# A change to a kernel

A Trainium2 kernel in raw Bass. Each change is traced through the code before it is run; then its result is given, and at the end why.

## The inputs

From the reference program:

~~~python
kernel_name = 'mk_gnn_resnorm_d1_gnn_r8_304728'
_drawn_inputs = setup_inputs
def setup_inputs(seed: int=0):
    np.random.seed(seed)
    _w = jnp.asarray
    def _rec_inputs():
        import jax
        import jax.numpy as jnp
        _gk = jax.random.key(seed)
        x = -0.000202 + 1 * jax.random.normal(jax.random.fold_in(_gk, 1), (12500, 64), jnp.float32)
        src = jax.random.randint(jax.random.fold_in(_gk, 2), (400000,), 0, 12500, jnp.int32)
        dst = jax.random.randint(jax.random.fold_in(_gk, 3), (400000,), 0, 12500, jnp.int32)
        _o = jnp.argsort(dst, stable=True)
        src = src[_o]
        dst = dst[_o]
        edge_attr_16 = 0.000196303 + 1.00016 * jax.random.normal(jax.random.fold_in(_gk, 11), (400000, 16), jnp.float32)
        return (x, src, dst, edge_attr_16)
    x, src, dst, edge_attr_16 = _rec_inputs()
    def _L0_gnn_setup():
        import jax, jax.numpy as jnp
        import numpy as np
        N_NODES = 12500
        N_EDGES = 200000
        HIDDEN = 64
        EDGE_DIM = 16
        key = jax.random.key(seed)
        ks = jax.random.split(key, 9)
        x = jax.random.normal(ks[0], (N_NODES, HIDDEN), dtype=jnp.float32)
        edge_index = jax.random.randint(ks[1], (2, N_EDGES), 0, N_NODES, dtype=jnp.int32)
        edge_attr = jax.random.normal(ks[2], (N_EDGES, EDGE_DIM), dtype=jnp.float32)
        s1 = 1.0 / np.sqrt(HIDDEN * 2 + EDGE_DIM)
        s2 = 1.0 / np.sqrt(HIDDEN)
        s3 = 1.0 / np.sqrt(HIDDEN * 2)
        W1 = jax.random.uniform(ks[3], (HIDDEN * 2 + EDGE_DIM, HIDDEN), jnp.float32, -s1, s1)
        b1 = jax.random.uniform(ks[4], (HIDDEN,), jnp.float32, -s1, s1)
        W2 = jax.random.uniform(ks[5], (HIDDEN, HIDDEN), jnp.float32, -s2, s2)
        b2 = jax.random.uniform(ks[6], (HIDDEN,), jnp.float32, -s2, s2)
        W3 = jax.random.uniform(ks[7], (HIDDEN * 2, HIDDEN), jnp.float32, -s3, s3)
        b3 = jax.random.uniform(ks[8], (HIDDEN,), jnp.float32, -s3, s3)
        return {'x': x, 'edge_index': edge_index, 'edge_attr': edge_attr, 'W1': W1, 'b1': b1, 'W2': W2, 'b2': b2, 'W3': W3, 'b3': b3}
    _L0_gnn_all = _L0_gnn_setup()
    _L0_gnn_in = {k: v for k, v in _L0_gnn_all.items() if k in ('W1', 'b1', 'W2', 'b2', 'W3', 'b3')}
    del _L0_gnn_all
    return {'x': x, 'src': src, 'dst': dst, 'edge_attr_16': edge_attr_16, 'L0_gnn_W1': _L0_gnn_in['W1'], 'L0_gnn_b1': _L0_gnn_in['b1'], 'L0_gnn_W2': _L0_gnn_in['W2'], 'L0_gnn_b2': _L0_gnn_in['b2'], 'L0_gnn_W3': _L0_gnn_in['W3'], 'L0_gnn_b3': _L0_gnn_in['b3']}
def setup_inputs(seed=0):
    import zlib
    import numpy as np
    out = dict(_drawn_inputs(seed))
    spreads = {}
    factors = {}
    for name, (base, spread) in spreads.items():
        noise = np.random.default_rng([zlib.crc32(name.encode()), seed]).standard_normal(out[name].shape)
        drawn = base * np.exp(spread * noise) if base else spread * noise
        out[name] = jnp.asarray(drawn.astype(out[name].dtype))
    for name, factor in factors.items():
        out[name] = (out[name] * factor).astype(out[name].dtype)
    return out
~~~

## The kernel

This version passes the check below. Parts that the changes do not touch are left out, as marked.

~~~python
import concourse.bass as bass
import concourse.mybir as mybir
from contextlib import ExitStack
def gnn_layer(nc, x, src, dst, edge_attr, W1, b1, W2, b2, W3, b3, out):
    F32, I32, F32R = mybir.dt.float32, mybir.dt.int32, mybir.dt.float32r
    ALU, ACT, AX = mybir.AluOpType, mybir.ActivationFunctionType, mybir.AxisListType
    P = 128
    N, H = x.shape
    E, D = edge_attr.shape
    T = 8
    HT = T // 2
    G = P * T
    FULL = E // G
    TT = (E - FULL * G) // P
    assert 0 < TT < T and E == FULL * G + TT * P and 2 * H == P and T * D == P
    NG = FULL + 1
# ... lines 17 to 22 stand in the diff
    N0 = (NT - 1) * P
    NREM = N - N0
    EPS = 1e-5
    C = HT * P
    B = 24
    BODIES = FULL // B
    S = 12
    CH = 8
    RING = 3
    NW = 6
    LEAD = 4
    CHUNKS = FULL // CH
    assert B % S == 0 and B == CH * RING and B % NW == 0 and FULL - CHUNKS * CH < CH - 1 and FULL > BODIES * B
    LT = B * G * N // (E * P)
    LN = LT * P
    PER_GROUP = LN // B
# ... lines 39 to 83 stand in the diff
            return ctx.enter_context(nc.sbuf_tensor(name, shape, dt))
        def pb(name, banks=()):
            return ctx.enter_context(nc.psum_tensor(name, [P, *banks, C], F32))
        def sem(name):
            return ctx.enter_context(nc.semaphore(name))
        node_d = nc.dram_tensor("node_terms", [NPAD, 2 * H], F32, kind="Internal").ap()
        sums = sb("sums", [P, NPAD])
        parts = sb("parts", [P, PARTS, NT, H], F32R)
        edge_in = sb("edge_in", [P, S, T, P])
        src_i = sb("src_i", [P, RING, CH, T], I32)
# ... lines 94 to 99 left out
        ident = sb("ident", [P, P])
        iota = sb("iota", [P, P])
        ones = sb("ones", [P, P])
# ... lines 103 to 108 left out
        w3a = sb("w3a", [P, H])
# ... lines 110 to 121 left out
        flags_i = sb("flags_i", [2, 1], I32)
        tail_dst = sb("tail_dst", [P, TT], I32)
        tail_ends = sb("tail_ends", [P, 2, TT])
        ends = sb("ends", [P, Q + 1])
# ... lines 126 to 137 stand in the diff
        msg = sb("msg", [P, HT, 2, H])
        beyond = sb("beyond", [P, 4, T])
        every = sb("every", [P, H])
        pair = sb("pair", [P, 2, 2, H])
        lot_T = sb("lot_T", [P, LN])
        y = sb("y", [P, T, H])
        term = sb("term", [P, T, H])
# ... lines 145 to 148 left out
        done_mark = sb("done_mark", [1, 1])
        in_ps = pb("in_ps", (2,))
# ... lines 151 to 160 stand in the diff
        s_w = sem("weights_loaded")
        s_chk = sem("check_step")
# ... lines 163 to 172 left out
        s_src = [sem(f"src_loaded{q}") for q in range(RING)]
        s_dst = [sem(f"dst_loaded{q}") for q in range(RING)]
        s_ea = [sem(f"ea_loaded{q}") for q in range(RING)]
# ... lines 176 to 179 left out
        s_xg = [sem(f"x_gathered{s}") for s in range(S)]
# ... lines 181 to 196 left out
        s_added = sem("window_added")
        s_find = sem("find_step")
        s_diag = sem("key_diag_made")
        s_keys = sem("keys_spread")
        s_rowsT = sem("rows_T_made")
        s_round = sem("round_done")
        s_picked = sem("rows_picked")
        s_row = sem("picked_tile_made")
# ... lines 205 to 227 left out
        lots, final = Lot("lot"), Lot("final")
        s_sums = sem("sums_complete")
        block = ctx.enter_context(nc.Block())
        ANY = 2
# ... lines 232 to 255 left out
        def done(k, v):
            return k * B + (v + 1)
        def ring(v):
            return v // CH % RING, v % CH
        def loaded(k, v):
            return k * 16 + 16 * (v // B + 1)
        @block.sync
        def _(sp):
# ... lines 264 to 302 left out
            def load_window(g, w):
                at = sp.value_load(base_i[0:1, bass.ds(g, 1)], min_val=0, max_val=LASTW)
# ... lines 305 to 347 left out
            with sp.Else():
                for q in range(RING):
                    sp.wait_ge(s_src[q], 16)
# ... lines 351 to 353 left out
                def load_any(g):
                    sp.dma_start(src_i[:, 0, 0, :], src_v[g]).then_inc(a_load, 16)
# ... lines 356 to 363 left out
                sp.dma_start(src_i[:, 0, 0, 0:TT], src_t).then_inc(a_load, 16)
# ... lines 365 to 368 left out
            first = LOTS * LT
            sp.dma_start(y[:, 0:LAST_T - 1, :], x[first * P:N0, :].rearrange("(k p) f -> p k f", p=P)).then_inc(final.x, 16)
            sp.dma_start(y[0:NREM, LAST_T - 1, :], x[N0:N, :]).then_inc(final.x, 16)
            sp.dma_start(term[:, :, :], node_v[:, first:NT, H:2 * H]).then_inc(final.term, 16)
            sp.wait_ge(final.norm, 1)
            sp.dma_start(out[first * P:N0, :].rearrange("(k p) f -> p k f", p=P), y[:, 0:LAST_T - 1, :]).then_inc(final.out, 16)
            sp.dma_start(out[N0:N, :], y[0:NREM, LAST_T - 1, :]).then_inc(final.out, 16)
            sp.wait_ge(final.out, 32)
        @block.gpsimd
        def _(pool):
            nc.gpsimd.memset(ident[:], 0.0).then_inc(s_ident, 1)
            pool.wait_ge(s_ident, 1)
            nc.gpsimd.affine_select(out=ident[:], in_=ident[:], compare_op=ALU.not_equal, fill=1.0, base=0,
                                    pattern=[[-1, P]], channel_multiplier=1).then_inc(s_ident, 1)
            nc.gpsimd.iota(iota[:], pattern=[[1, P]], base=0, channel_multiplier=0,
# ... lines 384 to 390 stand in the diff
            def gather(indices, to_slot, tiles, arrived):
                for t in range(tiles):
                    pool.indirect_dma_start(
                        out=edge_in[:, to_slot, t, XS], out_offset=None, in_=x[:, :],
                        in_offset=bass.IndirectOffsetOnAxis(ap=indices[:, t:t + 1], axis=0),
                    ).then_inc(arrived, 16)
            def fill(k, v, tiles):
                q, column_of = ring(v)
                if column_of == 0:
                    pool.wait_ge(s_src[q], loaded(k, v))
                    pool.nop(nofuse=True)
                gather(src_i[:, q, column_of, :], v % S, tiles, s_xg[v % S])
            for g in range(S):
# ... lines 404 to 406 left out
            with pool.If(general == 0):
                def refill(k, v, tiles):
# ... lines 409 to 419 stand in the diff
                gather(src_i[:, ring(FULL)[0], FULL % CH, :], FULL % S, TT, s_xg[FULL % S])
            with pool.Else():
                def gather_both(tiles):
                    gather(src_i[:, 0, 0, :], SRC, tiles, a_gath[SRC])
# ... lines 424 to 431 left out
        def _(act):
# ... lines 433 to 436 left out
            for a in range(2):
                half = slice(a * H, a * H + H)
# ... lines 439 to 451 left out
            nc.scalar.copy(sums[:, NPAD // 2:NPAD], zero_col[:, :].to_broadcast([P, NPAD - NPAD // 2])).then_inc(s_clear, 1)
            def place_ea(k, v, tail=False):
                q, column_of = ring(v)
                act.wait_ge(s_ea[q], loaded(k, v))
                if tail:
                    act.wait_ge(s_tail_ea, 16)
                nc.scalar.copy(edge_in[:, v % S, :, EA],
                               ea[:, q, column_of, :].rearrange("p (t d) -> p t d", d=D)).then_inc(s_eac, 1)
            def copy_inputs(k, v):
                act.wait_ge(s_in_T, done(k, v))
                nc.scalar.copy(in_T[:, :, :], in_ps[:, :, :]).then_inc(s_in_c, 1)
            def first_silu(k, v):
                act.wait_ge(s_z1, done(k, v))
                nc.scalar.activation(h_T[:, :], z1_ps[:, :], ACT.Silu, bias=b1_col[:, :]).then_inc(s_h, 1)
            def second_silu(k, v):
                act.wait_ge(s_biased, done(k, v))
                nc.scalar.activation(z2_ps[:, :], z2_ps[:, :], ACT.Silu, bias=zero_col[:, :]).then_inc(s_msg, 1)
            act.wait_ge(s_flag, 1)
            general = act.value_load(flags_i[0:1, 0:1], min_val=0, max_val=1)
            late = act.value_load(flags_i[1:2, 0:1], min_val=0, max_val=1)
# ... lines 472 to 492 stand in the diff
                if with_lot and u == LOT_STD:
                    deviation(lots, k - 1, LT)
            def redo(first):
                with act.Fori(0, LOTS) as b:
                    act.wait_ge(s_sums, 1)
                    read_lot(b + first, b)
                    update(lots, b + first, LT)
                    deviation(lots, b + first, LT)
            with act.If(general == 0):
                for g in range(LEAD):
                    place_ea(0, g)
                copy_inputs(0, 0)
# ... lines 505 to 517 stand in the diff
                def any_group(g, loaded_to, tiles):
                    act.wait_ge(a_load, loaded_to)
                    nc.scalar.copy(edge_in[:, SRC, 0:tiles, EA],
# ... lines 521 to 533 left out
        def _(dve):
# ... lines 535 to 543 left out
            nc.vector.memset(w_node[:, :, :, :], 0.0)
            nc.vector.memset(b_node[:, :, :], 0.0)
# ... lines 546 to 552 stand in the diff
            nc.vector.tensor_reduce(lo[:, :], dst_g[:, :, :], AX.X, ALU.min)
            step_of(nc.vector.tensor_scalar(base_g[:, :], dst_g[:, :, 0], float(LASTW), None, ALU.min))
            dve.wait_ge(s_ident, 2)
            for q in range(Q):
                last = nc.vector.tensor_scalar(base_diag[:, q, :], ident[:, :], base_g[:, q:q + 1], None, ALU.mult)
            step_of(last)
            dve.wait_ge(s_const, 4)
            nc.vector.tensor_copy(agg_ps[:, IOTA], iota[:, OH])
# ... lines 561 to 590 left out
            for n, (a, b) in enumerate(BANKS):
                first, second = (parts[:, i, a:b, :] for i in range(PARTS))
# ... lines 593 to 606 left out
            def prepare(k, v, tail=False):
                q, column_of = ring(v)
                dve.wait_ge(s_dst[q], loaded(k, v))
                if tail:
                    dve.wait_ge(s_tail_dst, 16 * 2)
                nc.vector.tensor_scalar(dst_rel[:, v % 2, :], dst_i[:, q, column_of, :], base_bc[:, bass.ds(k * B + v, 1)], None,
                                        ALU.subtract).then_inc(s_rel, 1)
                dve.wait_ge(s_rel, done(k, v))
                nc.vector.tensor_scalar(beyond[:, v % 4, :], dst_rel[:, v % 2, :], dst_rel[:, v % 2, 0:1], None, ALU.is_gt)
                nc.vector.tensor_tensor(
                    edge_in[:, v % S, :, OH], agg_ps[:, IOTA].unsqueeze(1).to_broadcast([P, T, WIN]),
                    dst_rel[:, v % 2, :].unsqueeze(2).to_broadcast([P, T, WIN]), ALU.is_equal).then_inc(s_oh, 1)
# ... lines 619 to 622 left out
            def add_bias(k, v):
                dve.wait_ge(s_z2, done(k, v))
                z2 = z2_ps[:, :].rearrange("p (k f) -> p k f", f=H)
                nc.vector.tensor_add(z2, z2, b2_rep[:, :].unsqueeze(1).to_broadcast([P, T, H])).then_inc(s_biased, 1)
            def pair_messages(k, v, tail=False):
                dve.wait_ge(s_msg, done(k, v))
                if tail:
                    for tile in range(TT, T):
                        at = tile % HT * P + tile // HT * H
                        ins = nc.vector.memset(z2_ps[:, at:at + H], 0.0)
                    ins.then_inc(s_cut, 1)
                    dve.wait_ge(s_cut, 1)
                nc.vector.tensor_reduce(every[:, :], z2_ps[:, :].rearrange("p (k f) -> p f k", f=H),
                                        AX.X, ALU.add).then_inc(s_every, 1)
                dve.wait_ge(s_every, done(k, v))
                messages = z2_ps[:, :].rearrange("p (c a f) -> p c a f", a=2, f=H)
                nc.vector.tensor_mul(messages, messages,
                                     beyond[:, v % 4, :].rearrange("p (a c) -> p c a", a=2).unsqueeze(3).to_broadcast([P, HT, 2, H])
                                     ).then_inc(s_masked, 1)
                dve.wait_ge(s_masked, done(k, v))
                nc.vector.tensor_reduce(pair[:, v % 2, 1, :], z2_ps[:, :].rearrange("p (k f) -> p f k", f=H),
                                        AX.X, ALU.add).then_inc(s_other, 1)
                dve.wait_ge(s_other, done(k, v))
                nc.vector.tensor_sub(pair[:, v % 2, 0, :], every[:, :], pair[:, v % 2, 1, :]).then_inc(s_pair, 1)
            def add_messages(k, v):
                at = window_start(k * B + v)
# ... lines 649 to 708 stand in the diff
                nc.vector.tensor_add(y[:, 0:m, :], y[:, 0:m, :], term[:, 0:m, :]).then_inc(of.res, 1)
                dve.wait_ge(of.res, n + 1)
                nc.vector.tensor_reduce(total[:, 0:m], y[:, 0:m, :], AX.X, ALU.add).then_inc(of.tot, 1)
            def squares(of, n, m):
                dve.wait_ge(of.tot, n + 1)
                nc.vector.scalar_tensor_tensor(out=y[:, 0:m, :], in0=total[:, 0:m].unsqueeze(2).to_broadcast([P, m, H]),
                                               scalar=-1.0 / H, in1=y[:, 0:m, :], op0=ALU.mult, op1=ALU.add).then_inc(of.cen, 1)
                dve.wait_ge(of.cen, n + 1)
                nc.vector.tensor_mul(term[:, 0:m, :], y[:, 0:m, :], y[:, 0:m, :]).then_inc(of.sq, 1)
            def variance(of, n, m):
                dve.wait_ge(of.sq, n + 1)
                nc.vector.tensor_reduce(var[:, 0:m], term[:, 0:m, :], AX.X, ALU.add).then_inc(of.sqr, 1)
                dve.wait_ge(of.sqr, n + 1)
                nc.vector.tensor_scalar(var[:, 0:m], var[:, 0:m], 1.0 / H, EPS, ALU.mult, ALU.add).then_inc(of.var, 1)
            def normalise(of, n, m):
                dve.wait_ge(of.std, n + 1)
                nc.vector.reciprocal(rstd[:, 0:m], rstd[:, 0:m]).then_inc(of.rstd, 1)
# ... lines 726 to 739 stand in the diff
                    squares(lots, k - 1, LT)
                if with_lot and u == LOT_SQ + 1:
# ... lines 742 to 759 stand in the diff
                    normalise(lots, b + first, LT)
            with dve.If(general == 0):
                for g in range(LEAD):
# ... lines 763 to 779 stand in the diff
                with dve.If(late == 1):
                    redo(LOTS)
            with dve.Else():
                any_tiles = edge_in[:, ANY, :, :]
                def any_group(g, loaded_to, tiles):
# ... lines 785 to 795 left out
                    with dve.Fori(0, NT) as k:
                        dve.wait_ge(a_rel, g * (NT + 1) + k + 1)
                        nc.vector.tensor_tensor(
                            any_tiles, iota[:, :].unsqueeze(1).to_broadcast([P, T, P]),
                            dst_rel[:, 0, :].unsqueeze(2).to_broadcast([P, T, P]), ALU.is_equal).then_inc(a_oh, 1)
                        dve.wait_ge(a_oh, g * NT + k + 1)
                        nc.vector.tensor_scalar(dst_rel[:, 0, :], dst_rel[:, 0, :], float(-P), None,
                                                ALU.add).then_inc(a_rel, 1)
                        dve.wait_ge(a_agg, g * NT + k + 1)
                        window = sums[H:P, bass.ds(k * P, P)]
                        nc.vector.tensor_add(window, window, agg_ps[H:P, 0:P]).then_inc(a_added, 1)
                for s in range(S):
                    dve.wait_ge(s_xg[s], 16 * tiles_of(s))
                nc.vector.memset(edge_in[:, SRC:DST + 1, :, :], 0.0).then_inc(a_clear, 1)
                with dve.Fori(0, FULL) as g:
                    any_group(g, g * 48 + 48, T)
                any_group(FULL, FULL * 48 + 48, TT)
# ... lines 813 to 819 stand in the diff
            normalise(final, 0, LAST_T)
        @block.tensor
        def _(pe):
            pe.wait_ge(s_ident, 2)
            pe.wait_ge(s_chk, 2)
            nc.tensor.matmul(z1_ps[:, 0:Q * P], ones[:, :], base_diag[:, :, :].rearrange("p q c -> p (q c)"),
                             start=True, stop=True).then_inc(s_base, 1)
            pe.wait_ge(s_chk, 9 + 3 * (Q + 1))
            nc.tensor.transpose(z2_ps[0:2, 0:P], outside[:, :], ident[:, :]).then_inc(s_out_T, 1)
            pe.wait_ge(s_x, 16 * 2)
            pe.wait_ge(s_w, 16 * n_weights)
            for n in range(len(BANKS) + 1):
                if n < len(BANKS):
# ... lines 833 to 835 left out
                    for j in range((b - a) // 2):
                        last = nc.tensor.transpose(in_ps[:, n % 2, j * P:(j + 1) * P],
                                                   xs[:, a + 2 * j:a + 2 * j + 2, :].rearrange("p k f -> p (k f)"), ident[:, :])
                    last.then_inc(s_xT, 1)
                if n:
# ... lines 841 to 844 left out
                    for j in range((b - a) // 2):
                        last = nc.tensor.matmul(pick_ps[(n - 1) % 2][:, j * 2 * P:(j + 1) * 2 * P],
                                                in_T[:, (n - 1) % 2, j * P:(j + 1) * P],
                                                w_node[:, :, :, :].rearrange("p a b f -> p (a b f)"), start=True, stop=True)
                    last.then_inc(s_node, 1)
            pe.wait_ge(s_nodec, len(BANKS))
            pe.wait_ge(s_flag, 1)
            def transpose_tiles(s):
                for t in range(T):
                    last = nc.tensor.transpose(in_ps[:, t // HT, t % HT * P:(t % HT + 1) * P],
                                               edge_in[:, s, t, :], ident[:, :])
                return last
            def transpose_inputs(k, v):
# ... lines 858 to 866 stand in the diff
                pe.wait_ge(s_in_c, done(k, v))
                nc.tensor.matmul(z1_ps[0:H, :], w_in[:, v % NW, :], in_T[:, 0, :], start=True, stop=True)
                nc.tensor.matmul(z1_ps[H:P, :], w_in[:, v % NW, :], in_T[:, 1, :], start=True, stop=True).then_inc(s_z1, 1)
            def by_edges():
                for c in range(HT):
                    last = nc.tensor.matmul(z2_ps[:, c * P:(c + 1) * P], h_T[:, c * P:(c + 1) * P], w2_bd[:, :],
                                            start=True, stop=True)
                return last
# ... lines 875 to 884 stand in the diff
                for i, tile in ((0, 0), (1, TT - 1 if tail else T - 1)):
# ... lines 886 to 953 stand in the diff
                def any_group(g, gathered):
                    pe.wait_ge(a_eac, g + 1)
                    for ends, w in ((SRC, w_in[:, 0, :]), (DST, w_dst[:, :])):
# ... lines 957 to 959 left out
                        for half in range(2):
                            last = nc.tensor.matmul(z1_ps[half * H:(half + 1) * H, :], w, in_T[:, half, :],
                                                    start=(ends == SRC), stop=(ends == DST))
                    last.then_inc(a_z1, 1)
# ... lines 964 to 967 left out
                    with pe.Fori(0, NT) as k:
                        pe.wait_ge(a_oh, g * NT + k + 1)
                        for t in range(T):
                            last = nc.tensor.matmul(agg_ps[H:P, 0:P], msg[:, t % HT, t // HT, :], edge_in[:, ANY, t, :],
                                                    start=(t == 0), stop=(t == T - 1))
                        last.then_inc(a_agg, 1)
                with pe.Fori(0, FULL) as g:
                    any_group(g, g * (16 * T) + 16 * T)
# ... lines 976 to 982 stand in the diff
    import concourse.bacc as _bacc
    from concourse import mybir as _mybir
# ... lines 985 to 987 left out
    for name in _INS:
        a = _np.ascontiguousarray(inputs[name])
        arrays[f"in_{name}_dram"] = a
        args.append(nc.dram_tensor(f"in_{name}_dram", a.shape, _mybir.dt.from_np(a.dtype), kind="ExternalInput").ap())
# ... lines 992 to 995 left out
~~~

## The check

Each version is built for the chip and then run in the instruction-level simulator with its race detector on. The run must end, and the outputs must be finite and agree with the reference within bounds. A version can fail by a data race, a semaphore race, a deadlock, NaN or inf, wrong values, a read of memory that it has not written, or a refusal by the build. The simulator fills memory that was never written with NaN and refuses most reads of bytes that still belong to an earlier tile.

## Change 1, to the kernel above

~~~diff
--- before.py
+++ after.py
@@ -17,6 +17,7 @@
     WIN = P - H - D
     LASTW = N - WIN
     IOTA, KEYS = slice(WIN, 2 * WIN), slice(2 * WIN, 2 * WIN + P)
+    UPD = slice(KEYS.stop, HT * P)
     OH, XS, EA = slice(0, WIN), slice(WIN, WIN + H), slice(WIN + H, P)
     NT = -(-N // P)
     NPAD = NT * P
@@ -39,45 +40,57 @@
     LOTS = BODIES - 1
     LAST_T = NT - LOTS * LT
     SETTLED = 4
-    LOT_READ, LOT_SUM, LOT_ZC, LOT_SILU, LOT_MEAN, LOT_SQ, LOT_STD, LOT_NORM, LOT_STORE = 8, 9, 10, 11, 12, 13, 14, 15, 17
-    assert LN % B == 0 and LAST_T == T and LT < T and SETTLED <= LOT_READ
+    LOT_READ, LOT_SUM, LOT_SILU, LOT_MEAN, LOT_SQ, LOT_STD, LOT_NORM, LOT_STORE = 8, (9, 10), 11, 12, 13, 14, 15, 17
+    LH = LT // 2
+    assert LN % B == 0 and LT % 2 == 0 and LAST_T == T and LT < T and SETTLED <= LOT_READ
     QF = FULL // P
     QR = FULL - QF * P
     Q = QF + 1
     PER_BODY = 21
     PICKED = T - 1
     PARTS = 2
-    HOTS = 3
+    ROW_SETS, HOTS = 3, 4
     HB = C // H
     ROUNDS = 2
+    PICK_BANKS = 3
     PLACES = ROUNDS * HB
     SETS = -(-NT // PLACES)
-    PLACE_MASK = P * (PLACES - 1)
     PIECES = [(r, c) for r in range(ROUNDS) for c in range(SETS) if c * PLACES + r * HB < NT]
     NP = len(PIECES)
-    assert P * PLACES * (1 << (SETS - 1).bit_length()) > NPAD and PER_BODY % HOTS == 0
+    FIRST = 3
+    ROW_MASK, PLACE_SHIFT = P - 1, (PLACES - 1).bit_length()
+    PLACE_MASK = P * (PLACES - 1)
+    SET_MASK = P * ((1 << (SETS - 1).bit_length()) - 1)
+    assert 1 << PLACE_SHIFT == PLACES and (SET_MASK + P) * PLACES > NPAD and SETS * P <= 1024
     def spot(piece):
-        return piece * B // (PER_BODY * NP)
-    KEY_MASK = sum(P * PLACES << i for i in range((SETS - 1).bit_length())) + P - 1
-    BEGUN = [spot(i * NP) for i in range(PER_BODY)]
-    HALF = [spot(i * NP + sum(r == 0 for r, _ in PIECES) - 1) for i in range(PER_BODY)]
-    ENDED = [spot(i * NP + NP - 1) for i in range(PER_BODY)]
-    TARGET = [e + 4 for e in ENDED]
-    assert len(set(BEGUN)) == len(set(t % B for t in TARGET)) == PER_BODY and max(TARGET) < B + S
-    FIRST_PICK, BODY_OF = min(TARGET), {t % B: i for i, t in enumerate(TARGET)}
+        return FIRST + piece * B // (PER_BODY * NP)
+    def ended(n, r):
+        return n * NP + max(j for j, (of, _) in enumerate(PIECES) if of == r)
+    PICKS = 0
+    while spot(ended(PICKS, ROUNDS - 1)) + LEAD + 1 < FULL:
+        PICKS += 1
+    BEGUN = [spot(n * NP) for n in range(PICKS)]
+    TARGET = [spot(ended(n, ROUNDS - 1)) + LEAD + 1 for n in range(PICKS)]
+    PICK_OF = {g: n for n, g in enumerate(TARGET)}
+    assert len(set(BEGUN)) == len(PICK_OF) == PICKS and all(e - NP * (ROW_SETS - 1) < n * NP for n in range(PICKS)
+                                                            for e in [ended(n, ROUNDS - 1)])
+    KEYS_IN, ROWS_IN, DIAG_IN = ({b - back: n for n, b in enumerate(BEGUN)} for back in (2, 2, 3))
+    HALF_STEP = PER_BODY * NP // (2 * B)
+    def read_in(n, r):
+        e = ended(n, r)
+        return spot(e) - (e < HALF_STEP or spot(e - HALF_STEP) < spot(e))
+    READ_IN = {}
+    for n in range(PICKS):
+        for r in range(ROUNDS):
+            READ_IN.setdefault(read_in(n, r), []).append((n, r))
     def picked(g):
-        i = BODY_OF.get(g % B)
-        return i is not None and 0 <= (g - TARGET[i]) // B < BODIES
+        return g in PICK_OF
     def tiles_of(g):
         return TT if g == FULL else T - picked(g)
     def rows_landed(k, v):
         def upto(g):
             return sum(tiles_of(h) for h in range(g % S, g + 1, S))
-        if isinstance(k, int):
-            return 16 * upto(k * B + v)
-        each = upto(2 * B + v) - upto(B + v)
-        assert all(upto(q * B + v) == upto(B + v) + (q - 1) * each for q in range(1, BODIES) if q * B + v < FULL)
-        return k * (16 * each) + 16 * (upto(B + v) - each)
+        return 16 * upto(k * B + v)
     ctx = ExitStack()
     with ctx:
         def sb(name, shape, dt=F32):
@@ -126,12 +139,13 @@
         ends_all = sb("ends_all", [P, 1])
         key_of = sb("key_of", [P, SETS])
         place_of = sb("place_of", [P, PLACES])
-        find_i = sb("find_i", [P, 2], I32)
-        find = sb("find", [P, 2])
-        key_diag = sb("key_diag", [P, P])
+        find_i = sb("find_i", [P, 3, CH], I32)
+        find = sb("find", [P, 2, CH])
+        ones_r = sb("ones_r", [P, P], F32R)
+        key_diag = sb("key_diag", [P, P], F32R)
         hot_place = [sb("hot_place0", [P, HOTS, HB]), sb("hot_place1", [P, HOTS, HB], I32)]
         kept = sb("kept", [P, HB, H])
-        rows_T = sb("rows_T", [P, HOTS, SETS, P], F32R)
+        rows_T = sb("rows_T", [P, ROW_SETS, SETS, P], F32R)
         dst_rel = sb("dst_rel", [P, 2, T])
         in_T = sb("in_T", [P, 2, C])
         h_T = sb("h_T", [P, C])
@@ -151,10 +165,10 @@
         z1_ps = pb("z1_ps")
         z2_ps = pb("z2_ps")
         agg_ps = pb("agg_ps")
-        pick_ps = [pb("pick_ps0"), pb("pick_ps1")]
-        upd_ps = pb("upd_ps")
+        pick_ps = [pb(f"pick_ps{i}") for i in range(PICK_BANKS)]
         s_zeroed = sem("zeroed")
         s_ident = sem("ident_made")
+        s_ones = sem("ones_made")
         s_const = sem("iotas_made")
         s_dst_g = sem("dst_g_loaded")
         s_x = sem("x_loaded")
@@ -384,7 +398,7 @@
                            allow_small_or_imprecise_dtypes=True).then_inc(s_const, 1)
             nc.gpsimd.iota(early[:], pattern=[[P * PER_GROUP, Q]], base=-PER_GROUP * SETTLED, channel_multiplier=PER_GROUP,
                            allow_small_or_imprecise_dtypes=True).then_inc(s_const, 1)
-            nc.gpsimd.iota(key_of[:], pattern=[[P * PLACES, SETS]], base=0, channel_multiplier=1,
+            nc.gpsimd.iota(key_of[:], pattern=[[P, SETS]], base=0, channel_multiplier=1,
                            allow_small_or_imprecise_dtypes=True).then_inc(s_const, 1)
             nc.gpsimd.iota(place_of[:], pattern=[[P, PLACES]], base=0, channel_multiplier=0,
                            allow_small_or_imprecise_dtypes=True).then_inc(s_const, 1)
@@ -409,11 +423,7 @@
                     pool.wait_ge(s_in_T, done(k, v - S))
                     pool.nop(nofuse=True)
                     fill(k, v, tiles)
-                turns = (FULL - S) // B
-                for k in range(turns):
-                    for v in range(S, S + B):
-                        refill(k, v, T - ((v % B) in BODY_OF))
-                for g in range(S + turns * B, FULL):
+                for g in range(S, FULL):
                     refill(0, g, tiles_of(g))
                 pool.wait_ge(s_in_T, FULL - S + 1)
                 pool.wait_ge(s_tail, 16)
@@ -472,21 +482,23 @@
             def read_lot(n, b):
                 nc.scalar.copy(lot_T[:, :], sums[:, bass.ds(b * LN, LN)]).then_inc(lots.read, 1)
             def update(of, n, m):
-                act.wait_ge(of.summed, n + 1)
+                act.wait_ge(of.summed, n * 2 + 2)
                 nc.scalar.activation(term[:, 0:m, :], term[:, 0:m, :], ACT.Silu, bias=zero_col[:, :]).then_inc(of.upd, 1)
             def deviation(of, n, m):
                 act.wait_ge(of.var, n + 1)
                 nc.scalar.activation(rstd[:, 0:m], var[:, 0:m], ACT.Sqrt).then_inc(of.std, 1)
                 nc.scalar.activation(tables[:, :], zero_col[:, :], ACT.Silu, bias=zero_col[:, :])
-            def step(k, u, with_lot=False):
-                first_silu(k, u + 1)
-                if not (isinstance(k, int) and k * B + u + 2 > FULL):
-                    copy_inputs(k, u + 2)
-                if not (isinstance(k, int) and k * B + u + LEAD > FULL):
-                    place_ea(k, u + LEAD, tail=isinstance(k, int) and k * B + u + LEAD == FULL)
-                second_silu(k, u + 1)
+            def step(g):
+                k, u = g // B, g % B
+                with_lot = 0 < k < BODIES
+                first_silu(0, g + 1)
+                if g + 2 <= FULL:
+                    copy_inputs(0, g + 2)
+                if g + LEAD <= FULL:
+                    place_ea(0, g + LEAD, tail=g + LEAD == FULL)
+                second_silu(0, g + 1)
                 if with_lot and u == LOT_READ:
-                    act.wait_ge(s_added, done(k, LOT_READ))
+                    act.wait_ge(s_added, done(0, g))
                     read_lot(k - 1, k - 1)
                 if with_lot and u == LOT_SILU:
                     update(lots, k - 1, LT)
@@ -505,13 +517,8 @@
                 first_silu(0, 0)
                 copy_inputs(0, 1)
                 second_silu(0, 0)
-                for u in range(B):
-                    step(0, u)
-                for k in range(1, BODIES):
-                    for u in range(B):
-                        step(k, u, with_lot=True)
-                for u in range(FULL - BODIES * B):
-                    step(BODIES, u)
+                for g in range(FULL):
+                    step(g)
                 with act.If(late == 1):
                     redo(LOTS)
             with act.Else():
@@ -546,7 +553,9 @@
             nc.vector.memset(w2_bd[:, :], 0.0)
             nc.vector.memset(zero_col[:, :], 0.0).then_inc(s_zeroed, 1)
             nc.vector.memset(no_node[:, :], -1)
-            nc.vector.memset(ones[:, :], 1.0)
+            nc.vector.memset(ones[:, :], 1.0).then_inc(s_ones, 1)
+            dve.wait_ge(s_ones, 1)
+            nc.vector.tensor_copy(ones_r[:, :], ones[:, :])
             nc.vector.memset(y[:, :, :], 0.0).then_inc(lots.out, 16)
             dve.wait_ge(s_dst_g, 5 * 16)
             nc.vector.tensor_reduce(hi[:, :], dst_g[:, :, :], AX.X, ALU.max)
@@ -649,60 +658,56 @@
                 dve.wait_ge(s_agg, done(k, v))
                 window = sums[:, bass.ds(at, WIN)]
                 nc.vector.tensor_add(window, window, agg_ps[:, OH]).then_inc(s_added, 1)
-            def find_rows(k, i):
-                v = TARGET[i % PER_BODY] + i // PER_BODY * B
-                n = k * PER_BODY + i
-                q, column_of = ring(v)
-                dve.wait_ge(s_src[q], loaded(k, v))
-                of = src_i[:, q, column_of, PICKED:PICKED + 1]
-                nc.vector.tensor_scalar(find_i[:, 0:1], of, KEY_MASK, None, ALU.bitwise_and).then_inc(s_find, 1)
-                nc.vector.tensor_scalar(find_i[:, 1:2], of, PLACE_MASK, None, ALU.bitwise_and).then_inc(s_find, 1)
-                dve.wait_ge(s_find, n * 3 + 2)
-                nc.vector.tensor_copy(find[:, :], find_i[:, :]).then_inc(s_find, 1)
-                dve.wait_ge(s_find, n * 3 + 3)
-                nc.vector.tensor_scalar(key_diag[:, :], ident[:, :], find[:, 0:1], None, ALU.mult).then_inc(s_diag, 1)
+            def find_rows(c):
+                q = c % RING
+                dve.wait_ge(s_src[q], 16 * (c // RING + 1))
+                of = src_i[:, q, :, PICKED]
+                nc.vector.tensor_scalar(find_i[:, 0, :], of, ROW_MASK, None, ALU.bitwise_and).then_inc(s_find, 1)
+                nc.vector.tensor_scalar(find_i[:, 1, :], of, PLACE_SHIFT, SET_MASK, ALU.logical_shift_right,
+                                        ALU.bitwise_and).then_inc(s_find, 1)
+                nc.vector.tensor_scalar(find_i[:, 2, :], of, PLACE_MASK, None, ALU.bitwise_and).then_inc(s_find, 1)
+                dve.wait_ge(s_find, (c - TARGET[0] // CH) * 5 + 3)
+                nc.vector.tensor_tensor(find[:, 0, :], find_i[:, 0, :], find_i[:, 1, :], ALU.add).then_inc(s_find, 1)
+                nc.vector.tensor_copy(find[:, 1, :], find_i[:, 2, :]).then_inc(s_find, 1)
+            def make_diag(n):
+                c, column_of = TARGET[n] // CH, TARGET[n] % CH
+                if n == 0 or TARGET[n - 1] // CH < c:
+                    find_rows(c)
+                dve.wait_ge(s_find, (c - TARGET[0] // CH) * 5 + 5)
+                nc.vector.tensor_scalar(key_diag[:, :], ident[:, :], find[:, 0, column_of:column_of + 1], None,
+                                        ALU.mult).then_inc(s_diag, 1)
+            def make_rows(n):
+                column_of = TARGET[n] % CH
                 for r in range(ROUNDS):
-                    nc.vector.tensor_tensor(hot_place[r][:, i % HOTS, :], place_of[:, r * HB:r * HB + HB],
-                                            find[:, 1:2].to_broadcast([P, HB]), ALU.is_equal)
-            def make_rows(k, i):
-                n = k * PER_BODY + i
+                    nc.vector.tensor_tensor(hot_place[r][:, n % HOTS, :], place_of[:, r * HB:r * HB + HB],
+                                            find[:, 1, column_of:column_of + 1].to_broadcast([P, HB]), ALU.is_equal)
                 dve.wait_ge(s_keys, n + 1)
-                nc.vector.tensor_tensor(rows_T[:, i % HOTS, :, :], agg_ps[:, KEYS].unsqueeze(1).to_broadcast([P, SETS, P]),
+                nc.vector.tensor_tensor(rows_T[:, n % ROW_SETS, :, :], agg_ps[:, KEYS].unsqueeze(1).to_broadcast([P, SETS, P]),
                                         key_of[:, :].unsqueeze(2).to_broadcast([P, SETS, P]), ALU.is_equal).then_inc(s_rowsT, 1)
-            def pick(k, i, r):
-                n = k * PER_BODY + i
-                dve.wait_ge(s_round, n * ROUNDS + (r + 1))
-                rows = pick_ps[r][:, :].rearrange("p (k f) -> p k f", f=H)
-                hot = hot_place[r][:, i % HOTS, :].unsqueeze(2).to_broadcast([P, HB, H])
+            def pick(n, r):
+                at = n * ROUNDS + r
+                dve.wait_ge(s_round, at + 1)
+                rows = pick_ps[at % PICK_BANKS][:, :].rearrange("p (k f) -> p k f", f=H)
+                hot = hot_place[r][:, n % HOTS, :].unsqueeze(2).to_broadcast([P, HB, H])
                 if r == 0:
-                    if not (isinstance(k, int) and n == 0):
+                    if n:
                         dve.wait_ge(s_row, n)
                     nc.vector.tensor_mul(kept[:, :, :], rows, hot).then_inc(s_picked, 1)
                 else:
-                    dve.wait_ge(s_picked, n * ROUNDS + 1)
+                    dve.wait_ge(s_picked, at)
                     dve.nop(nofuse=True)
                     nc.vector.copy_predicated(kept[:, :, :], hot, rows).then_inc(s_picked, 1)
-            def place_rows(k, i):
-                n = k * PER_BODY + i
-                dve.wait_ge(s_picked, n * ROUNDS + ROUNDS)
-                nc.vector.tensor_reduce(edge_in[:, TARGET[i] % S, PICKED, XS], kept[:, :, :].rearrange("p k f -> p f k"),
-                                        AX.X, ALU.add).then_inc(s_row, 1)
-            def beside(k, u):
-                for i in range(PER_BODY):
-                    if HALF[i] == u:
-                        pick(k, i, 0)
-                    if ENDED[i] == u:
-                        pick(k, i, 1)
-                        place_rows(k, i)
+                    dve.wait_ge(s_picked, at + 1)
+                    nc.vector.tensor_reduce(edge_in[:, TARGET[n] % S, PICKED, XS], kept[:, :, :].rearrange("p k f -> p f k"),
+                                            AX.X, ALU.add).then_inc(s_row, 1)
             dve.wait_ge(s_clear, 2)
             dve.wait_ge(s_flag, 1)
             general = dve.value_load(flags_i[0:1, 0:1], min_val=0, max_val=1)
             late = dve.value_load(flags_i[1:2, 0:1], min_val=0, max_val=1)
-            def add_term(of, n, m):
-                dve.wait_ge(of.z3, n + 1)
+            def add_term(of, n, a, b, ps, z3, by):
+                dve.wait_ge(of.z3, z3)
                 dve.wait_ge(of.term, n * 16 + 16)
-                nc.vector.tensor_add(term[:, 0:m, :], term[:, 0:m, :],
-                                     upd_ps[:, 0:m * H].rearrange("p (k f) -> p k f", f=H)).then_inc(of.summed, 1)
+                nc.vector.tensor_add(term[:, a:b, :], term[:, a:b, :], ps.rearrange("p (k f) -> p k f", f=H)).then_inc(of.summed, by)
             def mean(of, n, m, x_loaded):
                 dve.wait_ge(of.upd, n + 1)
                 dve.wait_ge(of.x, x_loaded)
@@ -726,14 +731,26 @@
                 dve.wait_ge(of.rstd, n + 1)
                 nc.vector.tensor_mul(y[:, 0:m, :], y[:, 0:m, :],
                                      rstd[:, 0:m].unsqueeze(2).to_broadcast([P, m, H])).then_inc(of.norm, 1)
-            def step(k, u, with_picks=True, with_lot=False):
-                if with_picks and u in BEGUN:
-                    find_rows(k, BEGUN.index(u) + 1)
-                pair_messages(k, u)
-                if with_picks:
-                    beside(k, u)
-                if with_lot and u == LOT_ZC:
-                    add_term(lots, k - 1, LT)
+            def step(g):
+                k, u = g // B, g % B
+                with_lot = 0 < k < BODIES
+                add_bias(0, g + 1)
+                if with_lot and u == LOT_READ + 1:
+                    dve.wait_ge(lots.read, k)
+                add_messages(0, g)
+                if with_lot and u in LOT_SUM:
+                    half = LOT_SUM.index(u)
+                    add_term(lots, k - 1, half * LH, half * LH + LH, agg_ps[:, UPD.start:UPD.start + LH * H],
+                             k * 2 - 1 + half, 1)
+                if g + LEAD <= FULL:
+                    prepare(0, g + LEAD, tail=g + LEAD == FULL)
+                pair_messages(0, g + 1, tail=g + 1 == FULL)
+                if g in ROWS_IN:
+                    make_rows(ROWS_IN[g])
+                if g in DIAG_IN:
+                    make_diag(DIAG_IN[g])
+                for n, r in READ_IN.get(g, ()):
+                    pick(n, r)
                 if with_lot and u == LOT_MEAN:
                     mean(lots, k - 1, LT, k * 16)
                 if with_lot and u == LOT_SQ:
@@ -742,18 +759,9 @@
                     variance(lots, k - 1, LT)
                 if with_lot and u == LOT_NORM:
                     normalise(lots, k - 1, LT)
-                if with_lot and u == LOT_READ + 1:
-                    dve.wait_ge(lots.read, k)
-                add_bias(k, u + 1)
-                add_messages(k, u)
-                if with_picks and u in BEGUN:
-                    make_rows(k, BEGUN.index(u) + 1)
-                at = u + LEAD
-                if not (isinstance(k, int) and k * B + at > FULL):
-                    prepare(k, at, tail=isinstance(k, int) and k * B + at == FULL)
             def redo(first):
                 with dve.Fori(0, LOTS) as b:
-                    add_term(lots, b + first, LT)
+                    add_term(lots, b + first, 0, LT, pick_ps[0][:, 0:LT * H], b * 2 + (first * 2 + 2), 2)
                     mean(lots, b + first, LT, (b + first) * 16 + 16)
                     squares(lots, b + first, LT)
                     variance(lots, b + first, LT)
@@ -763,17 +771,10 @@
                     if g >= 2:
                         dve.wait_ge(s_oh, g - 1)
                     prepare(0, g)
-                find_rows(0, 0)
-                make_rows(0, 0)
                 add_bias(0, 0)
-                for u in range(B):
-                    step(0, u)
-                for k in range(1, BODIES):
-                    for u in range(B):
-                        step(k, u, with_lot=True)
-                for u in range(FULL - BODIES * B):
-                    step(BODIES, u, with_picks=False)
-                pair_messages(0, FULL, tail=True)
+                pair_messages(0, 0)
+                for g in range(FULL):
+                    step(g)
                 add_messages(0, FULL)
                 dve.wait_ge(s_added, NG)
                 nc.vector.memset(done_mark[:, :], 0.0).then_inc(s_sums, 1)
@@ -813,7 +814,7 @@
                 dve.wait_ge(a_added, NG * NT)
                 nc.vector.memset(done_mark[:, :], 0.0).then_inc(s_sums, 1)
                 redo(0)
-            add_term(final, 0, LAST_T)
+            add_term(final, 0, 0, LAST_T, pick_ps[0][:, 0:LAST_T * H], 2, 2)
             mean(final, 0, LAST_T, 32)
             squares(final, 0, LAST_T)
             variance(final, 0, LAST_T)
@@ -858,9 +859,8 @@
                 pe.wait_ge(s_oh, done(k, v))
                 pe.wait_ge(s_eac, done(k, v))
                 pe.wait_ge(s_xg[v % S], rows_landed(k, v))
-                i = BODY_OF.get(v % B)
-                if i is not None and (not isinstance(k, int) or picked(k * B + v)):
-                    pe.wait_ge(s_row, (k + (v - TARGET[i]) // B) * PER_BODY + (i + 1))
+                if picked(k * B + v):
+                    pe.wait_ge(s_row, PICK_OF[k * B + v] + 1)
                 transpose_tiles(v % S).then_inc(s_in_T, 1)
             def first_layer(k, v):
                 pe.wait_ge(s_win[v % NW], k * (16 * (B // NW)) + 16 * (v // NW + 1))
@@ -875,10 +875,9 @@
             def second_layer(k, v):
                 pe.wait_ge(s_h, done(k, v))
                 by_edges().then_inc(s_z2, 1)
-            def spread_keys(k, i):
-                n = k * PER_BODY + i
+            def spread_keys(n):
                 pe.wait_ge(s_diag, n + 1)
-                nc.tensor.matmul(agg_ps[:, KEYS], ones[:, :], key_diag[:, :], start=True, stop=True).then_inc(s_keys, 1)
+                nc.tensor.matmul(agg_ps[:, KEYS], ones_r[:, :], key_diag[:, :], start=True, stop=True).then_inc(s_keys, 1)
             def wait_for_pair(k, v):
                 pe.wait_ge(s_pair, done(k, v))
             def sum_messages(k, v, tail=False):
@@ -886,68 +885,65 @@
                     last = nc.tensor.matmul(agg_ps[i * H:(i + 1) * H, OH], pair[:, v % 2, i, :], edge_in[:, v % S, tile, OH],
                                             start=True, stop=True)
                 last.then_inc(s_agg, 1)
-            def pick_piece(k, i, piece):
-                n = k * PER_BODY + i
+            def pick_piece(n, piece):
                 r, c = PIECES[piece]
+                at = n * ROUNDS + r
                 a = c * PLACES + r * HB
                 b = min(NT, a + HB)
                 if piece == 0:
                     pe.wait_ge(s_rowsT, n + 1)
-                if c == 0 and not (isinstance(k, int) and n == 0):
-                    pe.wait_ge(s_picked, (n - 1) * ROUNDS + (r + 1))
+                if c == 0 and at >= PICK_BANKS:
+                    pe.wait_ge(s_picked, at - PICK_BANKS + 1)
                 done_with = (r, c + 1) not in PIECES
                 for j in range(PARTS):
-                    last = nc.tensor.matmul(pick_ps[r][:, 0:(b - a) * H], rows_T[:, i % HOTS, c, :],
+                    last = nc.tensor.matmul(pick_ps[at % PICK_BANKS][:, 0:(b - a) * H], rows_T[:, n % ROW_SETS, c, :],
                                             parts[:, j, a:b, :].rearrange("p k f -> p (k f)"),
                                             start=(c == 0 and j == 0), stop=(done_with and j == PARTS - 1))
                 if done_with:
                     last.then_inc(s_round, 1)
-            def pieces(k, u):
-                for piece in range(PER_BODY * NP):
-                    if spot(piece) == u:
-                        pick_piece(k, piece // NP, piece % NP)
+            def pieces(g):
+                for piece in range(PICKS * NP):
+                    if spot(piece) == g:
+                        pick_piece(piece // NP, piece % NP)
             general = pe.value_load(flags_i[0:1, 0:1], min_val=0, max_val=1)
             late = pe.value_load(flags_i[1:2, 0:1], min_val=0, max_val=1)
-            def update(of, n, m, lot):
+            def update(of, ps, lot, m, by):
                 for t in range(m):
-                    last = nc.tensor.matmul(upd_ps[:, t * H:(t + 1) * H], lot[:, t * P:(t + 1) * P], w3a[:, :],
+                    last = nc.tensor.matmul(ps[:, t * H:(t + 1) * H], lot[:, t * P:(t + 1) * P], w3a[:, :],
                                             start=True, stop=True)
-                last.then_inc(of.z3, 1)
-            def step(k, u, with_picks=True, with_lot=False):
-                first_layer(k, u + 1)
-                if not (isinstance(k, int) and k * B + u + 2 > FULL):
-                    transpose_inputs(k, u + 2)
-                if with_lot and u == LOT_SUM:
+                last.then_inc(of.z3, by)
+            def step(g):
+                k, u = g // B, g % B
+                first_layer(0, g + 1)
+                if g + 2 <= FULL:
+                    transpose_inputs(0, g + 2)
+                pieces(g)
+                wait_for_pair(0, g)
+                second_layer(0, g + 1)
+                if g - 1 in ROWS_IN:
+                    pe.wait_ge(s_rowsT, ROWS_IN[g - 1] + 1)
+                if g in KEYS_IN:
+                    spread_keys(KEYS_IN[g])
+                sum_messages(0, g)
+                if 0 < k < BODIES and u in LOT_SUM:
+                    half = LOT_SUM.index(u)
                     pe.wait_ge(lots.read, k)
-                    update(lots, k - 1, LT, lot_T)
-                if with_picks:
-                    pieces(k, u)
-                wait_for_pair(k, u)
-                if with_picks and u in BEGUN:
-                    spread_keys(k, BEGUN.index(u) + 1)
-                second_layer(k, u + 1)
-                sum_messages(k, u)
+                    update(lots, agg_ps[:, UPD], lot_T[:, half * LH * P:(half + 1) * LH * P], LH, 1)
             def redo(first):
                 with pe.Fori(0, LOTS) as b:
                     pe.wait_ge(lots.read, b + (first + 1))
-                    update(lots, b + first, LT, lot_T)
-                pe.wait_ge(lots.summed, first + LOTS)
+                    update(lots, pick_ps[0], lot_T, LT, 2)
+                pe.wait_ge(lots.summed, (first + LOTS) * 2)
             with pe.If(general == 0):
                 transpose_inputs(0, 0)
                 first_layer(0, 0)
                 transpose_inputs(0, 1)
-                spread_keys(0, 0)
                 second_layer(0, 0)
-                for u in range(B):
-                    step(0, u)
-                for k in range(1, BODIES):
-                    for u in range(B):
-                        step(k, u, with_lot=True)
-                for u in range(FULL - BODIES * B):
-                    step(BODIES, u, with_picks=False)
+                for g in range(FULL):
+                    step(g)
                 wait_for_pair(0, FULL)
                 sum_messages(0, FULL, tail=True)
-                pe.wait_ge(lots.summed, LOTS)
+                pe.wait_ge(lots.summed, LOTS * 2)
                 with pe.If(late == 1):
                     redo(LOTS)
             with pe.Else():
@@ -976,7 +972,7 @@
                 any_group(FULL, 16 * (T * FULL + TT))
                 redo(0)
             pe.wait_ge(s_sums, 1)
-            update(final, 0, LAST_T, sums[:, LOTS * LN:NPAD])
+            update(final, pick_ps[0], sums[:, LOTS * LN:NPAD], LAST_T, 2)
 _INS = ["x", "src", "dst", "edge_attr_16", "L0_gnn_W1", "L0_gnn_b1", "L0_gnn_W2", "L0_gnn_b2", "L0_gnn_W3", "L0_gnn_b3"]
 def kernel(**inputs):
     import numpy as _np
~~~

### Trace

1. Hunks in order.
- `UPD` = columns 224..512 of `agg_ps` (WIN=48, OH 0..48, IOTA 48..96, KEYS 96..224).
- Constants: `LOT_SUM=(9,10)`, `LH`, `ROW_SETS=3`, `HOTS=4`, `PICK_BANKS=3`, global pick schedule (`BEGUN`, `TARGET`, `KEYS_IN`, `ROWS_IN`, `DIAG_IN`, `READ_IN`), `rows_landed` integer only.
- SBUF: `find_i` [P,3,8], `find` [P,2,8], new `ones_r`, F32R `key_diag`, `rows_T` by ROW_SETS.
- PSUM: third `pick_ps`, `upd_ps` dropped; `s_ones`.
- Pool: `key_of` step P; flat `refill` loop.
- ACT: `update` waits `summed` 2n+2; flat `step(g)`.
- DVE: `ones_r` copy; `find_rows` per chunk, `make_diag`, `make_rows`, `pick`; `add_term` in halves; `step` reordered, `pair_messages(g+1)`; prologue, redo, final.
- PE: `s_row` wait by `PICK_OF`; `spread_keys` on `ones_r`; bank rotation; `update` into UPD after `sum_messages`; redo and final on `pick_ps[0]`.

2. Numbers. FULL=390, TT=5, BODIES=16, NT=98, LT=6, LH=3, PLACES=16, SETS=7. PIECES: seven of round 0, six of round 1 (c=6: 104>98), NP=13. `spot(p)=3+8p//91`. BEGUN = 3+8n//7: 3,4,...,9,11. Last piece 13n+12: spot 4 for n=0, TARGET[0]=9; TARGET[n]=8+(104n+96)//91: 9,10,...,15,17. HALF_STEP=273//48=5. Asserts: 13n+12−26<13n; (896+128)·16>12544; 896≤1024; TARGET grows by at least 1. PSUM: 2+1+1+1+3=8 banks, the same total as before. UPD needs LH·H=192≤288 columns.

3. Keys. For source s: row s&127, tile s>>7, set s>>11, place s&1920. `(s>>4)&896` = 128·set. Key = row+128·set matches `key_of` = p+128c and is at most 895. Place compares with `place_of`=128j. The arithmetic agrees. The shift and the mask are both bit operations on int32; the add of two int32 inputs into fp32 is exact below 2^24. `ones_r` is written by the DVE copy after `s_ones`≥1; `spread_keys` waits `s_diag`, a later DVE completion. Both matmul operands are F32R, and both have an engine writer under their own name. Whether the builder accepts these forms the Trainium skill does not say.

4. Timing of pick n, b=BEGUN[n]: diag on DVE step b−3, keys on PE step b−2, rows on DVE step b−2, pieces on PE from step b. For n=0: steps 0,1,1,3. `s_find`: five increments per chunk; chunk TARGET[0]//8=1 waits 3, then 5; chunk 2 waits 8, 10. Every chunk from chunk 1 on holds a target, since TARGET skips one value in eight, so the counts stay consecutive until picks end.

5. `s_src` in `find_rows(c)`: 16(c//3+1) equals `loaded(0,v)` = 16(v//24+1) for v in chunk c. Is the load available in time? Diag for target t is made at step about t−9 (n=0: 0 for 9; n=7: b=11, step 8 for 17; n=6 has target 15 or 16 at step 6). Pool's `refill` of v waits only `s_in_T` of v−12, issued on PE step v−14, so the load is needed earlier by Pool. Can SP overwrite the ring slot before DVE reads it? Chunk c+3 needs gathers of chunk c finished, at best group 8c+7 refilled after PE step 8c−7, while `find_rows(c)` runs at DVE step about 8c−9. PE step 8c−7 follows `wait_for_pair(0,8c−8)`, made in DVE step 8c−9 before `make_diag` in that step. The SP waits are left out, so this cannot be closed or followed. The read is once per chunk and early, where the old reads lasted through the chunk, so the exposure shrinks.

6. `agg_ps` bank, PE against DVE. PE step g: `wait_for_pair(g)`, `second_layer`, optional `s_rowsT` wait, keys, `sum_messages(g)`, update. DVE step g−1 reads the bank in `add_messages(g−1)`, `add_term`, `prepare` (IOTA), all before `pair_messages(g)`, whose `s_pair` PE awaits; `make_rows` comes after it and is closed by `pe.wait_ge(s_rowsT, ROWS_IN[g-1]+1)`. Other direction: DVE step g `add_messages(g)` waits `s_agg` g+1, incremented by the last matmul of `sum_messages(g)`. Keys precede it, and the Trainium skill, "TensorE: Matmul & The Clock Gate", states that matmuls complete in program order, so keys are done.

7. The update at u=9,10 is issued after `sum_messages(0,g)`. Which DVE access of `agg_ps` can overlap it? `add_messages(0,g)` waits only `s_agg`≥g+1, then reads `agg_ps[:, OH]` on all 128 partitions. PE, after the `s_agg` increment, passes `pe.wait_ge(lots.read, k)`, long met since ACT's read at u=8, and issues three matmuls into `agg_ps[:, 224:416]` on all partitions. No wait on `s_added` stands between. First case: k=1, g=33: DVE waits `s_agg`≥34 and reads; PE writes UPD at the same moment. `add_term` waits `lots.z3`≥1 only after `add_messages`, which protects `add_term` and `prepare` but not the OH read. `agg_ps` is [P,512] fp32, one bank. The Trainium skill, "PSUM — Partial Sum Buffer", states that a TensorE write and a VectorE read in one bank and quadrant collide even at disjoint columns. Before the change this update went to the separate bank `upd_ps`. This is an unordered bank conflict, released by the same increment, in every lot.

8. Lot counts. PE gives `z3` 1 per half: 2k−1, 2k, matching `k*2-1+half`. `summed` 2 per lot matches ACT's 2n+2 and `LOTS*2`. UPD reuse at u=10 follows `wait_for_pair(g)`, made after `add_term` of u=9. Redo waits 2(b+first)+2 against increments of 2; final waits 2 against 2. `lot_T` halves are 384 columns each. Counts agree.

9. Pick banks and deadlock. Round at waits `s_picked`≥at−2. n=0: round 0 ends at piece 6, spot 3; spot(1)=3 is not smaller, read in step 3; round 1 ends at piece 12, spot 4, spot(7)=3<4, read in DVE step 3. PE step 4 runs `pieces` before `wait_for_pair(4)`, and needs `first_layer(5)` and `s_oh` for group 6 (step 2); ACT's `copy_inputs` come earlier. No cycle: `s_round` 2 arrives without DVE step 4. `transpose_inputs(9)` at PE step 7 finds `s_row`≥1. Slot 9's tile 7 is not gathered, as `tiles_of(9)`=7; for t≥12 the slot's previous group t−12 was transposed at PE step t−14, before rounds of step about t−5.

10. `key_diag` rewrite for n+1 follows `make_rows(n)`'s `s_keys` wait in the same step or earlier. `rows_T` slot n%3 is written at step b−2, after `s_keys`, issued after `pieces(b−2)`; pick n−3 ends at 13n−27, spot at most b−2, closed. `hot_place` slot n%4 is written at b−2; pick n−4 was read by step b−3 with completed `s_picked` waits. `find[:,1]` read in `make_rows(n)` precedes `make_diag` in the same step, whose rewrite follows an `s_find` wait on later DVE work.

11. Weighing. Build, counts and values hold on the printed lines. The bank conflict of step 7 has no closing line and is met at g=33; the SP ring question of step 5 rests on unseen lines. The forecast is a data race on `agg_ps`: update matmuls into UPD against the `add_messages` read.

Verdict before the run: it fails with a data race (chance of passing: 17 in 100).

### Result

The version failed with a data race.

~~~text
PsumBankConflict: PSUM bank conflict (core 0): DVE READ(agg_ps) and the earlier PE WRITE(agg_ps) both use PSUM bank 4, partitions 0-31, and nothing orders them: the earlier instruction is PE instruction #1404 and engine DVE is only synchronized with PE instructions through #1401.
Prior Instruction I-38968 :  PE Matmult out=[dt.float32@agg_ps_set+352:[[512, 128], [1, 64]]] in=[dt.float32@w3a_set:[[64, 128], [1, 64]], dt.float32@lot_T_set+256:[[768, 128], [1, 128]]] start_tensor_calc=True stop_tensor_calc=True tile_size=(128, 128) tile_position=(0, 0)  update:S[lot_z3_done]++1
Current Instruction I-20872 : DVE TensorTensor out=[dt.float32@sums_set:R[DVE_tmp_20875][[12544, 128], [1, 48]]] in=[dt.float32@sums_set:R[DVE_tmp_20875][[12544, 128], [1, 48]], dt.float32@agg_ps_set:[[512, 128], [1, 48]]] op=AluOpType.add  update:S[window_added]++1
~~~

## Trying a fix

Step 7 found this. PE #1404, counted on `lot_z3_done`, writes `agg_ps_set+352`: 224+128, the half's third update tile. DVE's `add_messages` read is synchronized only through #1401, the `sum_messages` matmul with `s_agg`. Issuing the update before `sum_messages` puts it under that increment.

~~~diff
--- before.py
+++ after.py
@@ -925,9 +925,9 @@
                 if g in KEYS_IN:
                     spread_keys(KEYS_IN[g])
-                sum_messages(0, g)
                 if 0 < k < BODIES and u in LOT_SUM:
                     half = LOT_SUM.index(u)
                     pe.wait_ge(lots.read, k)
                     update(lots, agg_ps[:, UPD], lot_T[:, half * LH * P:(half + 1) * LH * P], LH, 1)
+                sum_messages(0, g)
             def redo(first):
                 with pe.Fori(0, LOTS) as b:
~~~

`wait_for_pair` and the `s_rowsT` wait put earlier DVE accesses before the update; `s_agg` now follows it. At g=33, `lots.read` needs only ACT's step 32 and `s_added` 33, from `sum_messages(0, 32)`, so no cycle appears. No count or space changes. The remaining risk is a hidden fault, such as the unseen SP ring waits or a refused dtype form. Chance of passing: 86 in 100.

The patched version passed the check.

The run confirms the reorder: the PSUM conflict is gone, no cycle over `lots.read` appeared, and the check passed (the patched version was not run on a chip). The patch cures the fault. It gives up the overlap of the update's matmuls with the `add_messages` read in the two `LOT_SUM` steps of a lot, and `sum_messages` in those steps now also comes after the wait on `lots.read`; the move into `UPD` stays.

## Why change 1 failed

The rule is in the message and in the Trainium skill, "PSUM — Partial Sum Buffer": a TensorE write and a VectorE read in one bank and quadrant collide even at disjoint columns, so they need an order. In the original kernel the update wrote `upd_ps`, a separate bank, and needed none against `add_messages`.

By the PSUM page, a run on a chip would go wrong where the accesses overlap: a collision error and mostly wrong reads, here added into `sums` (not run).

The trace in hindsight. The forecast before the run was right. Step 7 decided it, with the pair that the message names; columns 224..416 recount correctly.

Step 5 is false at "waits only `s_in_T`": `refill` calls `fill`, which also waits `s_src[q]` when `column_of == 0`. Its "15 or 16" was left open; TARGET[6] = 8 + 720//91 = 15. Its "before `make_diag` in that step" is false: the first target of chunk c is 8c+1, for pick 7(c-1), so `find_rows(c)` runs in DVE step 8c-8, and no `make_diag` runs in step 8c-9. Step 10's "in the same step" is false for the rewrite of `find`: the last `make_rows` of a chunk runs one step before the `make_diag` that rewrites it, so the order there still holds. Step 5's "Chunk c+3 needs gathers of chunk c finished" guessed at left-out SP lines, and "long met" in step 7 was asserted, not traced.

The patched version keeps the new `find_rows`, `ones_r` and the F32R `key_diag`. So the build accepts the forms doubted in step 3, and the check reports no ring race from step 5.

To carry over. When a matmul output moves into a PSUM bank that another engine reads or writes, check every such access in the quadrants that the matmul writes, at other columns too. If the access comes after the new write, the increment it waits on, directly or through another engine's increment, can sit on a matmul or an explicit drain at or after that write; an increment on an earlier matmul, as here on the last one of `sum_messages`, does not cover the write.
